# Opening phase rescheduled: V projections spread over more parts, new homes for the last h quad and block 1's operands, reordered hand-over to the main loop

A Trainium2 kernel in raw Bass, reviewed for correctness before it was run.

## The reference

~~~python
import numpy as np
import jax
import jax.numpy as jnp
def _softmax(x, axis=-1):
    return jax.nn.softmax(x, axis=axis)
def _gelu(x):
    return jax.nn.gelu(x, approximate=True)
def _silu(x):
    return jax.nn.silu(x)
def _sigmoid(x):
    return jax.nn.sigmoid(x)
def _layernorm(x, axis=-1, eps=1e-05):
    m = jnp.mean(x, axis=axis, keepdims=True)
    v = jnp.var(x, axis=axis, keepdims=True)
    return (x - m) / jnp.sqrt(v + eps)
def _scatter_add(tgt, idx, src, axis=0):
    return tgt.at[idx].add(src)
def _segment_sum(src, seg, n):
    return jax.ops.segment_sum(src, seg, n)
kernel_name = 'mk_adj_preln_d1_adj_r2_d87f23'
def setup_inputs(seed: int=0):
    np.random.seed(seed)
    _w = jnp.asarray
    def _rec_inputs():
        import jax
        import jax.numpy as jnp
        _gk = jax.random.key(seed)
        x = -0.0002928 + 1 * jax.random.normal(jax.random.fold_in(_gk, 1), (4096, 512), jnp.float32)
        _a = jax.random.bernoulli(jax.random.fold_in(_gk, 2), 0.000976562, (4096, 4096))
        _a = jnp.logical_or(_a, jnp.swapaxes(_a, -1, -2))
        _a = jnp.logical_or(_a, jnp.eye(4096, dtype=bool))
        _af = _a.astype(jnp.float32)
        adj = _af
        return (x, adj)
    x, adj = _rec_inputs()
    def _L0_gnn_setup():
        import jax, jax.numpy as jnp
        import numpy as np
        import math
        SENT_DIM = 512
        N_SENT = 2048
        key = jax.random.key(seed)
        ks = jax.random.split(key, 8)
        D = SENT_DIM
        s = 1.0 / math.sqrt(D)
        return {'sent_embed': jax.random.normal(ks[0], (N_SENT, D), dtype=jnp.float32), 'adj_tensor': jax.random.randint(ks[1], (N_SENT, N_SENT), 0, 2).astype(jnp.float32), 'W_q': jax.random.uniform(ks[2], (D, D), jnp.float32, -s, s), 'b_q': jax.random.uniform(ks[3], (D,), jnp.float32, -s, s), 'W_k': jax.random.uniform(ks[4], (D, D), jnp.float32, -s, s), 'b_k': jax.random.uniform(ks[5], (D,), jnp.float32, -s, s), 'W_v': jax.random.uniform(ks[6], (D, D), jnp.float32, -s, s), 'b_v': jax.random.uniform(ks[7], (D,), jnp.float32, -s, s)}
    _L0_gnn_all = _L0_gnn_setup()
    _L0_gnn_in = {k: v for k, v in _L0_gnn_all.items() if k in ('W_q', 'b_q', 'W_k', 'b_k', 'W_v', 'b_v')}
    del _L0_gnn_all
    return {'x': x, 'adj': adj, 'L0_gnn_W_q': _L0_gnn_in['W_q'], 'L0_gnn_b_q': _L0_gnn_in['b_q'], 'L0_gnn_W_k': _L0_gnn_in['W_k'], 'L0_gnn_b_k': _L0_gnn_in['b_k'], 'L0_gnn_W_v': _L0_gnn_in['W_v'], 'L0_gnn_b_v': _L0_gnn_in['b_v']}
def reference(x, adj, L0_gnn_W_q, L0_gnn_b_q, L0_gnn_W_k, L0_gnn_b_k, L0_gnn_W_v, L0_gnn_b_v):
    import jax
    import jax.numpy as jnp
    def _L0_gnn_ref(sent_embed, adj_tensor, W_q, b_q, W_k, b_k, W_v, b_v):
        import jax, jax.numpy as jnp
        import numpy as np
        import math
        SENT_DIM = 512
        N_SENT = 2048
        q = sent_embed @ W_q.T + b_q
        k = sent_embed @ W_k.T + b_k
        v = sent_embed @ W_v.T + b_v
        scale = 1.0 / math.sqrt(sent_embed.shape[-1])
        z = scale * (q @ k.T)
        spare_z = z * adj_tensor
        spare_z = jnp.where(spare_z == 0.0, jnp.asarray(-10000.0, spare_z.dtype), spare_z)
        attn = jax.nn.softmax(spare_z, axis=1)
        out = attn @ v
        return jax.nn.relu(out)
    h = jnp.maximum(_layernorm(x, axis=-1), 0.0)
    x = x + _L0_gnn_ref(h, adj, L0_gnn_W_q, L0_gnn_b_q, L0_gnn_W_k, L0_gnn_b_k, L0_gnn_W_v, L0_gnn_b_v)
    return x
_drawn_inputs = setup_inputs
def setup_inputs(seed=0):
    import zlib
    import numpy as np
    out = dict(_drawn_inputs(seed))
    spreads = {}
    factors = {'L0_gnn_W_q': 5.579,
     'L0_gnn_b_q': 8.0,
     'L0_gnn_W_k': 5.623,
     'L0_gnn_b_k': 8.0,
     'L0_gnn_b_v': 3.31}
    for name, (base, spread) in spreads.items():
        noise = np.random.default_rng([zlib.crc32(name.encode()), seed]).standard_normal(out[name].shape)
        drawn = base * np.exp(spread * noise) if base else spread * noise
        out[name] = jnp.asarray(drawn.astype(out[name].dtype))
    for name, factor in factors.items():
        out[name] = (out[name] * factor).astype(out[name].dtype)
    return out
~~~

## The kernel before

This version passed the check below.

Parts that the change does not touch are left out, as marked.

~~~python
from contextlib import ExitStack
import concourse.bass as bass
from concourse import mybir
F32 = mybir.dt.float32
F16 = mybir.dt.float16
I32 = mybir.dt.int32
ALU = mybir.AluOpType
ACT = mybir.ActivationFunctionType
AX_X = mybir.AxisListType.X
ABSMAX = bass.bass_isa.ReduceOp.absmax
P = 128
NODES = 4096
DIM = 512
KC = DIM // P
TILES = NODES // P
QW = 512
QH = QW // 2
QT = QW // P
BLOCKS = NODES // QW
PAIRS = TILES // 2
STEPS = BLOCKS * PAIRS
QUAD = 4
QUADS = TILES // QUAD
LEAD = 19
SLOTS = 20
ADJ_BUFS = 3
G_BUFS = 3
G_OPEN = 4
V_BUFS = 3
OPS = 7
A11, A12, A22, S1, S2, S3, S4, A21 = range(8)
T1, T3, T2, T4 = range(4)
CHUNK_ORDER = (0, 2, 1, 3)
EPS = 1e-5
SCALE = 1.0 / DIM ** 0.5
UNIT = 1.0e4
TINY = 1e-30
EXPONENT = 0x7F800000
WARM_UPS = 9
HEADROOM = (16.0, 4.0)
P_SCALE = 16384.0
LOG_P_SCALE = 9.70406052783923
HI_LO = ((0, 0), (0, 1), (1, 0))
def adj_preln_attention(nc, x, adj_t, wq, bq, wk, bk, wv_t, bv, out, g_dram, v_dram, h_dram):
    ctx = ExitStack()
    with ctx:
        def sb(name, shape, dt):
            return ctx.enter_context(nc.sbuf_tensor(name, shape, dt))
        def pb(name, shape, dt=F32):
            return ctx.enter_context(nc.psum_tensor(name, shape, dt))
        def sem(name):
            return ctx.enter_context(nc.semaphore(name))
        slots = sb("slots", [P, SLOTS, 2, QW], F32)
        g_buf = sb("g_buf", [P, G_BUFS, 2, OPS, 2, P], F16)
        v_buf = sb("v_buf", [P, V_BUFS, 2, 2, DIM], F16)
        h_buf = [sb(f"h_buf{u}", [P, 2, 2, KC, QW], F16) for u in range(2)]
        spare = sb("spare", [P, 4 * DIM], F32)
        adj_own = [sb(f"adj_own{u}", [P, 2, QW], F32) for u in range(ADJ_BUFS - 1)]
        p_buf = sb("p_buf", [P, 5, 2, QW], F16)
        o_rows = sb("o_rows", [P, QUAD, DIM], F32)
        run_min = sb("run_min", [P, 2, QW], F32)
        acc = sb("acc", [P, 2, QW], F32)
# ... lines 63 to 65 left out
        um_tmp = sb("um_tmp", [P, 2, QH], F32)
        dm_tmp = sb("dm_tmp", [P, 2, QH], F32)
        mm_tmp = sb("mm_tmp", [P, 2, QH], F32)
        bv_all = sb("bv_all", [P, DIM], F32)
        ident = sb("ident", [P, P], F32)
        zeros = sb("zeros", [P, P], F32)
        ones = sb("ones", [P, 1], F32)
        log_p = sb("log_p", [P, 1], F32)
        col_min = sb("col_min", [P, QT], F32)
        row_inv = sb("row_inv", [P, QT], F32)
        row_out = sb("row_out", [P, QT], F32)
        u_cols = sb("u_cols", [P, KC], F32)
        dots = sb("dots", [P, TILES], F32)
        c_all = sb("c_all", [P, TILES], F32)
        mag = [sb("mag_v", [P, KC], F32), sb("mag_m", [P, KC + 1], F32)]
        mag_all = [sb("mag_all_v", [P, KC], F32), sb("mag_all_m", [P, KC + 1], F32)]
# ... lines 82 to 99 left out
        wq_raw = in_slots(10, 2).rearrange("p (k n) -> p k n", k=KC)
        wv_pair = in_slots(16, 2).bitcast(F16).rearrange("p (s k n) -> p s k n", s=2, k=KC)
        m_pair = in_slots(18, 2).bitcast(F16).rearrange("p (s k n) -> p s k n", s=2, k=KC)
        g_stage = in_slots(14, 2).rearrange("p (o u n) -> p o u n", o=8, u=2)
        first_t_stage = in_slots(4, 2).rearrange("p (k n) -> p k n", k=KC)
        quad_third = in_slots(12, 2).bitcast(F16).rearrange("p (s k n) -> p s k n", s=2, k=KC)
        g_last = spare[:, :].bitcast(F16)[:, 0:2 * OPS * 2 * P].rearrange("p (s o j n) -> p s o j n", s=2, o=OPS, j=2)
        adj_buf = [adj_own[0][:, :, :], adj_own[1][:, :, :],
                   spare[:, 0:2 * QW].rearrange("p (t n) -> p t n", t=2)]
        x_rows = spare[:, 2 * QW:4 * QW].rearrange("p (t n) -> p t n", t=2)
        x_tail = run_min
        p_hi = [p_buf[:, u, :, :] for u in range(3)]
        p_lo = [p_buf[:, 3 + u, :, :] for u in range(2)]
        x_quad = [o_rows[:, :, :],
                  p_buf[:, 0:4, :, :].rearrange("p a t n -> p (a t n)").bitcast(F32).rearrange("p (t n) -> p t n", t=QUAD)]
        normal = [acc[:, u, :] for u in range(2)]
        w_all = floor_b[:, :]
        dot_waste = half_min
        u_row = half_min[0:1, :]
        bq_wide = row_acc[:, :].rearrange("p (k n) -> p k n", k=KC)
        a_bank = [pb(f"za{u}", [P, QW]) for u in range(2)]
        b_bank = pb("zb", [P, QW])
        d_bank = pb("zd", [P, QW])
        o_bank = [pb(f"o{t}", [P, DIM]) for t in range(QT)]
        m_bank = [a_bank[0], a_bank[1], b_bank, d_bank]
        hT_bank = [o_bank[u][:, :].rearrange("p (k n) -> p k n", k=KC) for u in range(2)]
        gT_bank = o_bank[3]
        w_bank, bq_bk_bank, u_bank = o_bank[3], o_bank[2][:, 0:1], o_bank[2][:, KC:2 * KC]
        u_row_bank = o_bank[1][0:1, :]
        def v_bank(t):
            return o_bank[3] if t == 1 or t == 3 else o_bank[2]
        wv_loaded = sem("wv_loaded")
        wk_loaded = sem("wk_loaded")
# ... lines 133 to 224 left out
        def slot(i):
            return slots[:, i % SLOTS, :, :]
        def g_of(i):
            if i < PAIRS and i % G_OPEN == G_OPEN - 1:
                return g_last
            return g_buf[:, i % G_OPEN if i < PAIRS else i % G_BUFS, :, :, :, :]
        def quad_h(q):
            if q == 0:
                return h_buf[0][:, 0, :, :, :]
            return (h_buf[1][:, 1, :, :, :], h_buf[1][:, 0, :, :, :], quad_third)[(q - 1) % 3]
        def block_h(s):
            return h_buf[s % 2][:, 0, :, :, :]
        def block_t(s):
            return h_buf[s % 2][:, 1, :, :, :].rearrange("p s k (j n) -> p s k j n", j=2)
        def h_loads(s):
            return (s + s % 2) // 2
        def adj_slot(i):
            return i % 2 if i < PAIRS else (i - PAIRS) % ADJ_BUFS
        def adj_loads(i):
            if i < PAIRS:
                return i // 2 + 1
            return (i - PAIRS) // ADJ_BUFS + 1 + (PAIRS // 2 if adj_slot(i) < 2 else 0)
        def seen(i):
            return (PAIRS - 1) * (i // PAIRS) + i % PAIRS
        def added(i):
            return (PAIRS - 1) * (i // PAIRS) + max(i % PAIRS, 1)
        def opening_pair(k):
            g, i = k // QUAD, k % QUAD
            pair = 2 * (g - 2) + i // 2
            return pair if i % 2 == 1 and 0 <= pair < PAIRS else -1
        PARTS = QUAD * (QUADS + 2) + 1
        block = ctx.enter_context(nc.Block())
        @block.sync
        def _(sp):
            x_quads = x.rearrange("(g t p) d -> g p t d", t=QUAD, p=P)
            out_quads = out.rearrange("(g t p) d -> g p t d", t=QUAD, p=P)
            def load_x(q):
                if q >= 2:
                    sp.wait_ge(normed, QUAD * (q - 2) + QUAD)
                sp.dma_start(x_quad[q % 2], x_quads[q]).then_inc(x_loaded[q % 2], 16)
            def load_adj(i):
                if i < PAIRS:
                    if i >= 2:
                        sp.wait_ge(weighted, i - 1)
                elif i < PAIRS + 2:
                    sp.wait_ge(weighted, i - 1)
                elif i == PAIRS + 2:
                    sp.wait_ge(za_ready, 4 * PAIRS)
                else:
                    sp.wait_ge(weighted, i - ADJ_BUFS + 1)
                sp.dma_start(adj_buf[adj_slot(i)], adj_t[i // PAIRS, i % PAIRS]).then_inc(adj_loaded[adj_slot(i)], 16)
            def load_g(i):
                if i < PAIRS + G_BUFS:
                    sp.wait_ge(za_ready, 4 * (PAIRS - 1))
                else:
                    sp.wait_ge(za_ready, 4 * (i - G_BUFS) + 4)
                sp.dma_start(g_buf[:, i % G_BUFS, :, :, :, :], g_dram[i % PAIRS]).then_inc(g_loaded[i % G_BUFS], 16)
            def load_v(n):
                if n < V_BUFS:
                    sp.wait_ge(v_stored[n], 16 * ((PAIRS - 1 - n) // V_BUFS + 1))
                else:
                    sp.wait_ge(o_done, QT * (n - V_BUFS) + QT)
                sp.dma_start(v_buf[:, n % V_BUFS, :, :, :], v_dram[n % PAIRS]).then_inc(v_loaded[n % V_BUFS], 16)
            def load_h(s):
                if s == 1:
                    sp.wait_ge(gT_ready, KC * 5 + KC)
                    sp.wait_ge(h_stored[1], 16 * 2)
                    sp.wait_ge(h_stored[0], 16)
                else:
                    sp.wait_ge(za_ready, 4 * (PAIRS * (s - 1)))
                sp.dma_start(block_h(s), h_dram[s]).then_inc(h_loaded[s % 2], 16)
            def load_x_rows(s, a):
                if a == 0 and s > 0:
                    sp.wait_ge(finished, QUAD * s)
                if a == 2:
                    sp.wait_ge(finished, QUAD * s + 2)
                sp.dma_start(x_rows, x_quads[s][:, a:a + 2, :]).then_inc(x_back, 16)
            def store_v(j):
                sp.wait_ge(v_lo_ready, 2 * j + 2)
                sp.dma_start(v_dram[j], v_buf[:, j % V_BUFS, :, :, :]).then_inc(v_stored[j % V_BUFS], 16)
# ... lines 305 to 307 left out
            def store_h(q):
                sp.wait_ge(h_lo_ready, QUAD * q + QUAD)
                sp.dma_start(h_dram[q], quad_h(q)).then_inc(h_stored[(q - 1) % 3], 16)
            def store_out(s, a):
                sp.wait_ge(finished, QUAD * s + a + 2)
                sp.dma_start(out_quads[s][:, a:a + 2, :], o_rows[:, a:a + 2, :]).then_inc(stored[a // 2], 16)
            for j, b in enumerate((bq, bk)):
                sp.dma_start(b_cols[:, j, :], b.rearrange("(k p) -> p k", p=P),
# ... lines 316 to 320 left out
            load_x(1)
            sp.dma_start(bv_all[:, :], bv.rearrange("(o n) -> o n", o=1).partition_broadcast(P)
                         .rearrange("p o n -> p (o n)")).then_inc(bv_loaded, 16)
            load_x(2)
            load_adj(0)
            load_adj(1)
            for g in range(QUADS + 2):
                if 1 <= g < QUADS:
                    store_h(g)
                if 1 <= g <= QUADS:
                    store_v(2 * g - 1)
                if g >= 2:
                    store_g(2 * (g - 2))
                    store_g(2 * (g - 2) + 1)
                if g == QUADS - 1:
                    load_h(1)
                if 2 <= 2 * g - 3 < PAIRS:
                    load_adj(2 * g - 3)
                if g < QUADS:
                    store_v(2 * g)
                if g + 3 < QUADS:
                    load_x(g + 3)
                if 2 <= 2 * g - 2 < PAIRS:
                    load_adj(2 * g - 2)
            for u in range(G_OPEN):
                sp.wait_ge(g_stored[u], 16 * PAIRS // G_OPEN)
            load_g(PAIRS)
            load_g(PAIRS + 1)
            load_adj(PAIRS)
            for n in range(-3, STEPS):
                s, j = n // PAIRS, n % PAIRS
# ... lines 352 to 355 left out
                if n + LEAD + 1 < STEPS:
                    load_adj(n + LEAD + 1)
                if j == 0 and s + 2 < BLOCKS:
                    load_h(s + 2)
# ... lines 360 to 370 left out
            for t in range(QT):
                sp.wait_ge(finished, QUAD * last + t + 1)
                sp.dma_start(out_quads[last][:, t, :], o_rows[:, t, :]).then_inc(stored[t], 16)
            sp.wait_ge(stored[0], 16 * BLOCKS)
            sp.wait_ge(stored[1], 16 * BLOCKS)
# ... lines 376 to 378 left out
        def _(pool):
            nc.gpsimd.memset(zeros[:, :], 0.0).then_inc(zeros_ready, 1)
            nc.gpsimd.memset(ident[:, :], 0.0).then_inc(ident_zero, 1)
            nc.gpsimd.memset(ones[:, :], 1.0).then_inc(ones_ready, 1)
            nc.gpsimd.memset(log_p[:, :], LOG_P_SCALE).then_inc(ones_ready, 1)
            pool.wait_ge(ident_zero, 1)
            nc.gpsimd.affine_select(out=ident[:, :], in_=ident[:, :], compare_op=ALU.not_equal, fill=1.0,
# ... lines 386 to 391 left out
        def _(pe):
            def transpose_h(t):
                pe.wait_ge(normed, t + 1)
                if t >= 2:
                    pe.wait_ge(h_lo_ready, t - 1)
# ... lines 397 to 399 left out
            def project_v(t):
                pe.wait_ge(h_lo_ready, t + 1)
                pe.wait_ge(wv_lo_ready, KC)
                if t == 1:
                    pe.wait_ge(w_copied, 1)
                elif t == 0:
                    pe.wait_ge(u_copied, 1)
                elif t >= 4:
                    pe.wait_ge(v_lo_ready, t)
                else:
                    pe.wait_ge(v_lo_ready, t - 1)
                h = quad_h(t // QUAD)
                span = slice(t % QUAD * P, (t % QUAD + 1) * P)
                for k in range(KC):
                    for m, (a, b) in enumerate(HI_LO):
                        mm = pe.matmul(v_bank(t)[:, :], h[:, a, k, span], wv_pair[:, b, k, :],
                                       start=(k == 0 and m == 0), stop=(k == KC - 1 and m == 2))
                mm.then_inc(v_ready, 1)
            def project_g(q, i):
                pe.wait_ge(h_lo_ready, QUAD * q + QUAD)
                pe.wait_ge(m_lo_ready, KC)
                if q == 0 and i == 0:
                    pe.wait_ge(v_lo_ready, 4)
                else:
                    pe.wait_ge(g_copied, KC * q + i)
                h, c = quad_h(q), CHUNK_ORDER[i]
                for k in range(KC):
                    for m, (a, b) in enumerate(HI_LO):
                        mm = pe.matmul(gT_bank[:, :], m_pair[:, a, k, c * P:(c + 1) * P], h[:, b, k, :],
                                       start=(k == 0 and m == 0), stop=(k == KC - 1 and m == 2))
                mm.then_inc(gT_ready, 1)
            def of_h(s, half, cols):
                return [[block_h(s)[:, b, 2 * half + j, cols * QH:(cols + 1) * QH] for j in range(2)] for b in range(2)]
            def of_t(s, k):
                return [[block_t(s)[:, b, k, j, :] for j in range(2)] for b in range(2)]
            def product(i, bank, op, right, fresh):
# ... lines 436 to 440 left out
                return mm
            def scores(i, piece):
                s, j = i // PAIRS, i % PAIRS
                a = a_bank[i % 2]
# ... lines 445 to 494 left out
            def turn_min(s, bank):
                pe.wait_ge(half_min_ready, s + 1)
                if s == 0:
                    pe.wait_ge(v_lo_ready, TILES)
                else:
                    pe.wait_ge(c12_copied, min(PAIRS * s + PAIRS + 1, STEPS))
                for b in range(QT):
                    mm = pe.transpose(bank[:, b * P:(b + 1) * P], half_min[:, b * P:(b + 1) * P], ident[:, :])
                mm.then_inc(min_turned, 1)
            def widen_min(s, bank):
                pe.wait_ge(col_min_ready, s + 1)
                if s == 0:
                    pe.wait_ge(g_copied, KC * QUADS)
                for b in range(QT):
                    mm = pe.transpose(bank[:, b * P:(b + 1) * P], col_min[:, b:b + 1].to_broadcast([P, P]),
# ... lines 510 to 553 left out
            for k in range(PARTS):
                g, i = k // QUAD, k % QUAD
                begun, ended = opening_pair(k), opening_pair(k - 1)
                if begun >= 0:
                    scores(begun, 0)
                if ended >= 0:
                    scores(ended, 2)
                if g < QUADS:
                    project_v(k)
                if begun >= 0:
                    scores(begun, 1)
                if ended >= 0:
                    scores(ended, 3)
                if g + 1 < QUADS:
                    transpose_h(k + QUAD)
                if 1 <= g <= QUADS:
                    project_g(g - 1, i)
            for i in (PAIRS, PAIRS + 1):
                for piece in range(4):
                    scores(i, piece)
            turn_min(0, o_bank[2])
            scores(PAIRS + 2, 0)
            scores(PAIRS + 2, 1)
            widen_min(0, o_bank[3])
            scores(PAIRS + 2, 2)
            scores(PAIRS + 2, 3)
            for n in range(STEPS):
                s, j = n // PAIRS, n % PAIRS
                more = n + LEAD < STEPS
                if more:
                    scores(n + LEAD, 0)
                if j == PAIRS - 1:
                    sum_rows(s)
# ... lines 587 to 589 left out
                if more:
                    scores(n + LEAD, 1)
                weigh_v(n, 1)
                if j == PAIRS - 2 and s + 1 < BLOCKS:
# ... lines 594 to 601 left out
        def _(act):
# ... lines 603 to 606 left out
            def normalise(t):
                act.wait_ge(rstd_ready, t // QUAD + 1)
                if t >= 2:
                    act.wait_ge(hT_ready, t - 1)
                    act.wait_ge(dots_done, t - 1)
                nc.scalar.activation(normal[t % 2], x_quad[t // QUAD % 2][:, t % QUAD, :], ACT.Relu,
                                     bias=shift[:, t:t + 1], scale=rstd[:, t:t + 1]).then_inc(normed, 1)
            def high_h(t):
                q = t // QUAD
                act.wait_ge(hT_ready, t + 1)
                if q >= 4 and t % QUAD == 0:
                    act.wait_ge(gT_ready, KC * (q - 3) + KC)
                    act.wait_ge(h_stored[(q - 1) % 3], 16 * ((q - 1) // 3))
                nc.scalar.copy(quad_h(q)[:, 0, :, t % QUAD * P:(t % QUAD + 1) * P], hT_bank[t % 2][:, :, :]
                               ).then_inc(h_hi_ready, 1)
            def high_v(t):
                j = t // 2
                act.wait_ge(v_ready, t + 1)
                if j >= V_BUFS:
                    act.wait_ge(v_stored[j % V_BUFS], 16 * (j // V_BUFS))
                nc.scalar.copy(v_buf[:, j % V_BUFS, t % 2, 0, :], v_bank(t)[:, :]).then_inc(v_hi_ready, 1)
            def copy_g(q, i):
                c = CHUNK_ORDER[i]
                act.wait_ge(gT_ready, KC * q + i + 1)
                act.wait_ge(g_lo_ready, 4 * q + 2 * (i // 2))
                to = g_stage[:, A11:A21 + 1:A21 - A11, :, :] if i % 2 == 0 else g_stage[:, A12:A22 + 1, :, :]
                nc.scalar.activation(to.rearrange("p t u n -> p u t n"),
                                     gT_bank[:, :].rearrange("p (u t n) -> p u t n", u=2, t=2),
# ... lines 635 to 639 left out
                    if j == 0 and pair >= G_OPEN:
                        act.wait_ge(za_ready, 4 * (pair - G_OPEN) + 4)
                        act.wait_ge(g_stored[pair % G_OPEN], 16 * (pair // G_OPEN))
                    nc.scalar.copy(g_of(pair)[:, 0, :, j, :], g_stage[:, 0:OPS, u, :]).then_inc(g_hi_ready, 1)
            def high_t(s, k):
                if s == 1:
                    act.wait_ge(gT_ready, KC * QUADS)
                    act.wait_ge(h_stored[0], 16 * 3)
                act.wait_ge(t_seq, 8 * s + (3, 5, 6, 8)[k])
                stage = first_t_stage if s == 0 else o_rows
                nc.scalar.copy(block_t(s)[:, 0, k, :, :].rearrange("p j n -> p (j n)"), stage[:, k, :]
                               ).then_inc(t_hi_ready, 1)
            def key_term(i, t):
                k = 2 * (i % PAIRS) + t
                return c_all[:, k:k + 1]
            def copy_m1(i):
                act.wait_ge(za_ready, 4 * i + 1)
# ... lines 657 to 686 left out
            def copy_c12(i):
# ... lines 688 to 690 left out
                nc.scalar.activation(slot(i)[:, 0, QH:QW], a_bank[i % 2][:, 0:QH], ACT.Identity, bias=key_term(i, 0),
                                     scale=kappa[:, 0:1]).then_inc(c12_copied, 1)
            def exp(n):
                act.wait_ge(lowered, n + 1)
                nc.scalar.activation(slot(n), slot(n), ACT.Exp, bias=log_p[:, 0:1], scale=-UNIT
                                     ).then_inc(p_ready, 1)
            def high_p(n):
# ... lines 698 to 700 left out
                nc.scalar.copy(p_hi[n % 3], slot(n)).then_inc(p_hi_ready, 1)
            def copy_floor(s, bank):
                act.wait_ge(min_wide, s + 1)
                if s > 0:
# ... lines 705 to 737 left out
            for k in range(PARTS):
                g, i = k // QUAD, k % QUAD
                begun, ended = opening_pair(k), opening_pair(k - 1)
                if begun >= 0:
                    copy_m1(begun)
# ... lines 743 to 746 left out
                if k == 1:
                    high_m(0)
                    high_m(1)
                if k == 2:
                    high_m(2)
                    high_m(3)
                if g < QUADS:
                    high_v(k)
                if begun >= 0:
                    copy_u2(begun)
                    copy_m7(begun)
                if ended >= 0:
                    copy_c12(ended)
                if i == 2 and 1 <= g <= QUADS:
                    high_g(g - 1, 0)
                if i == 0 and 2 <= g <= QUADS + 1:
                    high_g(g - 2, 1)
                if g + 1 < QUADS:
                    high_h(k + QUAD)
                if k in (5, 6):
                    high_t(0, 2 * (k - 5))
                    high_t(0, 2 * (k - 5) + 1)
                if k in (36, 37):
                    high_t(1, 2 * (k - 36))
                    high_t(1, 2 * (k - 36) + 1)
                if i == 2 and g + 2 < QUADS:
                    square_root(g + 2)
                if k + QUAD + 1 < TILES:
                    normalise(k + QUAD + 1)
                if 1 <= g <= QUADS:
                    copy_g(g - 1, i)
            for n in range(-3, STEPS):
# ... lines 779 to 785 left out
                    copy_o(s - 1, 3)
                if more:
                    copy_m1(n + LEAD)
                    copy_m2(n + LEAD)
                if soon and not first:
                    exp(n + 2)
                if more:
                    copy_u2(n + LEAD)
                    copy_m7(n + LEAD)
                if first:
                    copy_floor(s + 1, a_bank[0])
                if n == -1:
                    copy_floor(0, o_bank[3])
                if soon and not first:
                    high_p(n + 2)
                if s >= 0 and s + 2 < BLOCKS:
                    if j == 9:
                        high_t(s + 2, 0)
                    if j == 10:
                        high_t(s + 2, 1)
                        high_t(s + 2, 2)
                    if j == 11:
                        high_t(s + 2, 3)
                if more:
                    copy_u4(n + LEAD)
                    copy_d(n + LEAD)
                if n == -1:
                    exp(0)
                    high_p(0)
                    exp(1)
                    high_p(1)
                if first:
                    exp(n + 2)
                    high_p(n + 2)
                if j == PAIRS - 1 and s >= 0:
# ... lines 821 to 825 left out
        def _(dve):
# ... lines 827 to 843 left out
            def row_stats(t):
                q = t // QUAD
                if t % QUAD == 0:
                    dve.wait_ge(x_loaded[q % 2], 16 * (q // 2 + 1))
                    if q > 0:
                        dve.wait_ge(aggregated, QUAD * q)
                v.bn_stats(stats[:, t % QUAD, :], x_quad[q % 2][:, t % QUAD, :]).then_inc(stats_ready, 1)
            def aggregate(t):
                dve.wait_ge(stats_ready, t + 1)
# ... lines 853 to 876 left out
            def row_dot(t):
                dve.wait_ge(normed, t + 1)
                dve.wait_ge(w_copied, 1)
                if t:
# ... lines 881 to 888 left out
            def low_h(t):
# ... lines 890 to 892 left out
                v.tensor_tensor(h[:, 1, :, span], hT_bank[t % 2][:, :, :], h[:, 0, :, span], ALU.subtract
                                ).then_inc(h_lo_ready, 1)
            def low_v(t):
                dst = v_buf[:, t // 2 % V_BUFS, t % 2, :, :]
                dve.wait_ge(v_hi_ready, t + 1)
# ... lines 898 to 912 left out
                for u in range(2):
                    g = g_of(2 * q + u)
                    dve.wait_ge(g_hi_ready, 4 * q + 2 * j + u + 1)
                    v.tensor_tensor(g[:, 1, :, j, :], g_stage[:, 0:OPS, u, :], g[:, 0, :, j, :], ALU.subtract
                                    ).then_inc(g_lo_ready, 1)
            def combine_t(s, part):
                stage = (first_t_stage if s == 0 else o_rows).rearrange("p k (j n) -> p k j n", j=2)
                h, done = block_h(s), 8 * s
                def whole(half, cols):
                    return [h[:, b, 2 * half:2 * half + 2, cols * QH:(cols + 1) * QH] for b in range(2)]
                if part == 0:
                    if s == 0:
                        dve.wait_ge(h_lo_ready, QUAD)
                    else:
                        dve.wait_ge(h_loaded[s % 2], 16 * h_loads(s))
                    if s == 1:
                        dve.wait_ge(normed, TILES - QUAD)
                    if s >= 3:
                        dve.wait_ge(stored[0], 16 * (s - 2))
                    hi, lo = whole(0, 0)
                    v.tensor_tensor(stage[:, T1, :, :], hi, lo, ALU.add).then_inc(t_seq, 1)
                    hi, lo = whole(0, 1)
                    v.tensor_tensor(stage[:, T3, :, :], hi, lo, ALU.add).then_inc(t_seq, 1)
                if part == 1:
                    if s >= 3:
                        dve.wait_ge(stored[1], 16 * (s - 2))
                    dve.wait_ge(t_seq, done + 2)
                    v.tensor_tensor(stage[:, T1, :, :], stage[:, T3, :, :], stage[:, T1, :, :], ALU.subtract
                                    ).then_inc(t_seq, 1)
                    hi, lo = whole(1, 1)
                    v.tensor_tensor(stage[:, T2, :, :], hi, lo, ALU.add).then_inc(t_seq, 1)
                if part == 2:
                    dve.wait_ge(t_seq, done + 4)
                    v.tensor_tensor(stage[:, T3, :, :], stage[:, T2, :, :], stage[:, T3, :, :], ALU.subtract
                                    ).then_inc(t_seq, 1)
                    v.tensor_tensor(stage[:, T2, :, :], stage[:, T2, :, :], stage[:, T1, :, :], ALU.subtract
                                    ).then_inc(t_seq, 1)
                if part == 3:
                    hi, lo = whole(1, 0)
                    v.tensor_tensor(stage[:, T4, :, :], hi, lo, ALU.add).then_inc(t_seq, 1)
                    dve.wait_ge(t_seq, done + 7)
                    v.tensor_tensor(stage[:, T4, :, :], stage[:, T4, :, :], stage[:, T2, :, :], ALU.subtract
                                    ).then_inc(t_seq, 1)
            def low_t(s, k):
                stage = first_t_stage if s == 0 else o_rows
                t = block_t(s)[:, :, k, :, :].rearrange("p s j n -> p s (j n)")
                dve.wait_ge(t_hi_ready, KC * s + k + 1)
                v.tensor_tensor(t[:, 1, :], stage[:, k, :], t[:, 0, :], ALU.subtract).then_inc(t_lo_ready, 1)
            def add_c11(i):
                dve.wait_ge(m1_copied, i + 1)
                dve.wait_ge(m2_copied, i + 1)
                if i >= SLOTS:
                    dve.wait_ge(summed, added(i - SLOTS))
                v.tensor_tensor(slot(i)[:, 0, 0:QH], mm_tmp[:, 0, :], mm_tmp[:, 1, :], ALU.add).then_inc(c11_added, 1)
            def add_c2(i):
                dve.wait_ge(u2_copied, i + 1)
                dve.wait_ge(m7_copied, i + 1)
# ... lines 970 to 979 left out
            def negate(i):
                dve.wait_ge(weighted, i + 1)
                v.scalar_tensor_tensor(out=slot(i), in0=slot(i), scalar=0.0, in1=slot(i),
                                       op0=ALU.is_equal, op1=ALU.subtract).then_inc(negated, 1)
            def see_min(i):
                j = i % PAIRS
                dve.wait_ge(negated, i + 1)
# ... lines 987 to 990 left out
                elif j > 1:
                    dve.wait_ge(min_seen, seen(i - 1))
                    v.tensor_tensor(run_min[:, :, :], run_min[:, :, :], slot(i), ALU.min).then_inc(min_seen, 1)
            def halve_min(s):
                dve.wait_ge(min_seen, seen(PAIRS * s + PAIRS - 1))
                v.tensor_tensor(half_min[:, :], run_min[:, 0, :], run_min[:, 1, :], ALU.min
                                ).then_inc(half_min_ready, 1)
            def columns_min(s, bank):
                dve.wait_ge(min_turned, s + 1)
                v.tensor_reduce(col_min[:, :], bank[:, :].rearrange("p (b n) -> p b n", b=QT), AX_X, ALU.min
                                ).then_inc(col_min_ready, 1)
            def lower(n):
                s, j = n // PAIRS, n % PAIRS
                dve.wait_ge(floor_ready, s + 1)
                dve.wait_ge(min_seen, seen(n + 1) if j == 0 else seen(n))
                v.tensor_tensor(slot(n), slot(n), floor_b[:, :].unsqueeze(1).to_broadcast([P, 2, QW]), ALU.subtract
                                ).then_inc(lowered, 1)
# ... lines 1008 to 1106 left out
            for k in range(PARTS + 2):
# ... lines 1108 to 1110 left out
                if whole >= 0:
                    add_c2(whole)
                if i == 3 and g + 2 < QUADS:
                    quad_rstd(g + 2)
                if i == 2 and 1 <= g <= QUADS:
                    combine_g(g - 1, 0)
                if i == 0 and 2 <= g <= QUADS + 1:
                    combine_g(g - 2, 1)
                if k == 0:
# ... lines 1120 to 1122 left out
                if k == 1:
                    low_m(0)
                    low_m(1)
                if k == 2:
                    low_m(2)
                    low_m(3)
                if g < QUADS:
                    low_v(k)
                if i == 2 and 1 <= g <= QUADS:
                    low_g(g - 1, 0)
                if i == 0 and 2 <= g <= QUADS + 1:
                    low_g(g - 2, 1)
                if g + 1 < QUADS:
                    low_h(k + QUAD)
                if half >= 0:
                    add_c11(half)
                if whole >= 0:
                    weigh(whole)
                if k + QUAD < TILES:
                    row_dot(k + QUAD)
                if whole >= 0:
                    negate(whole)
                if seen_pair >= 0:
                    see_min(seen_pair)
                if k in (4, 5):
                    combine_t(0, 2 * (k - 4))
                    combine_t(0, 2 * (k - 4) + 1)
                if k in (6, 7):
                    low_t(0, 2 * (k - 6))
                    low_t(0, 2 * (k - 6) + 1)
                if 32 <= k < 36:
                    combine_t(1, k - 32)
                if k in (37, 38):
                    low_t(1, 2 * (k - 37))
                    low_t(1, 2 * (k - 37) + 1)
                if i == 1 and g + 2 < QUADS:
                    for t in range(QUAD):
                        row_stats(QUAD * (g + 2) + t)
                    for t in range(QUAD):
                        aggregate(QUAD * (g + 2) + t)
                    quad_var(g + 2)
                if i == 3 and g + 1 < QUADS:
                    key_terms(g + 1)
            add_c11(PAIRS)
            add_c2(PAIRS)
            halve_min(0)
            weigh(PAIRS)
            add_c11(PAIRS + 1)
            negate(PAIRS)
            see_min(PAIRS)
            add_c2(PAIRS + 1)
            columns_min(0, o_bank[2])
            weigh(PAIRS + 1)
            add_c11(PAIRS + 2)
            negate(PAIRS + 1)
            lower(0)
            add_c2(PAIRS + 2)
            lower(1)
            see_min(PAIRS + 1)
            low_p(0)
            for n in range(STEPS):
                s, j = n // PAIRS, n % PAIRS
                first = j == PAIRS - 2 and s + 1 < BLOCKS
                i = n + LEAD
                more, scored = i < STEPS, i - 1 < STEPS
                if first:
                    halve_min(s + 1)
                elif n + 2 < STEPS:
                    lower(n + 2)
                if scored:
                    weigh(i - 1)
# ... lines 1194 to 1197 left out
                if first:
                    columns_min(s + 1, a_bank[0])
                if scored:
                    negate(i - 1)
# ... lines 1202 to 1235 left out
_INS = ["x", "adj", "L0_gnn_W_q", "L0_gnn_b_q", "L0_gnn_W_k", "L0_gnn_b_k", "L0_gnn_W_v", "L0_gnn_b_v"]
def kernel(**inputs):
# ... lines 1238 to 1246 left out
    for name in _INS:
        a = _np.ascontiguousarray(laid[name])
        arrays[f"in_{name}"] = a
        args.append(nc.dram_tensor(f"in_{name}", a.shape, _mybir.dt.from_np(a.dtype), kind="ExternalInput").ap())
    out = nc.dram_tensor("out", (NODES, DIM), F32, kind="ExternalOutput").ap()
    g_dram = nc.dram_tensor("g_dram", (PAIRS, P, 2, OPS, 2, P), F16, kind="Internal").ap()
    v_dram = nc.dram_tensor("v_dram", (PAIRS, P, 2, 2, DIM), F16, kind="Internal").ap()
    h_dram = nc.dram_tensor("h_dram", (QUADS, P, 2, KC, QW), F16, kind="Internal").ap()
# ... lines 1255 to 1258 left out
~~~

## The change

The opening phase has crowded parts while the last nine parts carry no V projection. The change skips V in eight busy parts (`NO_V`) and lets the 32 tiles run on to part 39. It moves quad 7 into `o_rows` and block 1's combination stage into `x_quad[1]`, so that block 1's operands can be built from part 28 instead of 32. The exp table is touched early, and the minimum, floor and first exp steps are reordered so that the main loop starts sooner.

~~~diff
--- before.py
+++ after.py
@@ -30,8 +30,11 @@
 OPS = 7
 A11, A12, A22, S1, S2, S3, S4, A21 = range(8)
 T1, T3, T2, T4 = range(4)
 CHUNK_ORDER = (0, 2, 1, 3)
+PARTS = QUAD * (QUADS + 2) + 1
+NO_V = (5, 7, 11, 15, 19, 23, 27, 31)
+V_PARTS = [k for k in range(PARTS) if k not in NO_V][:TILES]
 EPS = 1e-5
 SCALE = 1.0 / DIM ** 0.5
 UNIT = 1.0e4
 TINY = 1e-30
@@ -68,8 +71,9 @@
         mm_tmp = sb("mm_tmp", [P, 2, QH], F32)
         bv_all = sb("bv_all", [P, DIM], F32)
         ident = sb("ident", [P, P], F32)
         zeros = sb("zeros", [P, P], F32)
+        exp_first = sb("exp_first", [P, 1], F32)
         ones = sb("ones", [P, 1], F32)
         log_p = sb("log_p", [P, 1], F32)
         col_min = sb("col_min", [P, QT], F32)
         row_inv = sb("row_inv", [P, QT], F32)
@@ -111,8 +115,10 @@
         p_hi = [p_buf[:, u, :, :] for u in range(3)]
         p_lo = [p_buf[:, 3 + u, :, :] for u in range(2)]
         x_quad = [o_rows[:, :, :],
                   p_buf[:, 0:4, :, :].rearrange("p a t n -> p (a t n)").bitcast(F32).rearrange("p (t n) -> p t n", t=QUAD)]
+        quad_last = o_rows.rearrange("p t n -> p (t n)").bitcast(F16).rearrange("p (s k n) -> p s k n", s=2, k=KC)
+        second_t_stage = x_quad[1]
         normal = [acc[:, u, :] for u in range(2)]
         w_all = floor_b[:, :]
         dot_waste = half_min
         u_row = half_min[0:1, :]
@@ -230,13 +236,17 @@
             return g_buf[:, i % G_OPEN if i < PAIRS else i % G_BUFS, :, :, :, :]
         def quad_h(q):
             if q == 0:
                 return h_buf[0][:, 0, :, :, :]
+            if q == QUADS - 1:
+                return quad_last
             return (h_buf[1][:, 1, :, :, :], h_buf[1][:, 0, :, :, :], quad_third)[(q - 1) % 3]
         def block_h(s):
-            return h_buf[s % 2][:, 0, :, :, :]
+            return h_buf[s % 2][:, s % 2, :, :, :]
         def block_t(s):
-            return h_buf[s % 2][:, 1, :, :, :].rearrange("p s k (j n) -> p s k j n", j=2)
+            return h_buf[s % 2][:, 1 - s % 2, :, :, :].rearrange("p s k (j n) -> p s k j n", j=2)
+        def t_stage(s):
+            return (first_t_stage, second_t_stage)[s] if s < 2 else o_rows
         def h_loads(s):
             return (s + s % 2) // 2
         def adj_slot(i):
             return i % 2 if i < PAIRS else (i - PAIRS) % ADJ_BUFS
@@ -251,9 +261,10 @@
         def opening_pair(k):
             g, i = k // QUAD, k % QUAD
             pair = 2 * (g - 2) + i // 2
             return pair if i % 2 == 1 and 0 <= pair < PAIRS else -1
-        PARTS = QUAD * (QUADS + 2) + 1
+        def v_tile(k):
+            return V_PARTS.index(k) if k in V_PARTS else -1
         block = ctx.enter_context(nc.Block())
         @block.sync
         def _(sp):
             x_quads = x.rearrange("(g t p) d -> g p t d", t=QUAD, p=P)
@@ -286,11 +297,11 @@
                     sp.wait_ge(o_done, QT * (n - V_BUFS) + QT)
                 sp.dma_start(v_buf[:, n % V_BUFS, :, :, :], v_dram[n % PAIRS]).then_inc(v_loaded[n % V_BUFS], 16)
             def load_h(s):
                 if s == 1:
-                    sp.wait_ge(gT_ready, KC * 5 + KC)
-                    sp.wait_ge(h_stored[1], 16 * 2)
-                    sp.wait_ge(h_stored[0], 16)
+                    sp.wait_ge(gT_ready, KC * 4 + KC)
+                    sp.wait_ge(v_ready, QUAD * 4 + QUAD)
+                    sp.wait_ge(h_stored[0], 16 * 2)
                 else:
                     sp.wait_ge(za_ready, 4 * (PAIRS * (s - 1)))
                 sp.dma_start(block_h(s), h_dram[s]).then_inc(h_loaded[s % 2], 16)
             def load_x_rows(s, a):
@@ -323,26 +334,23 @@
                          .rearrange("p o n -> p (o n)")).then_inc(bv_loaded, 16)
             load_x(2)
             load_adj(0)
             load_adj(1)
-            for g in range(QUADS + 2):
-                if 1 <= g < QUADS:
+            for k in range(PARTS + 2):
+                g, i = k // QUAD, k % QUAD
+                if i == 0 and 1 <= g < QUADS:
                     store_h(g)
-                if 1 <= g <= QUADS:
-                    store_v(2 * g - 1)
-                if g >= 2:
+                if k - 1 in V_PARTS and v_tile(k - 1) % 2 == 1:
+                    store_v(v_tile(k - 1) // 2)
+                if i == 1 and 2 <= g < QUADS + 2:
                     store_g(2 * (g - 2))
                     store_g(2 * (g - 2) + 1)
-                if g == QUADS - 1:
+                if k == 25:
                     load_h(1)
-                if 2 <= 2 * g - 3 < PAIRS:
-                    load_adj(2 * g - 3)
-                if g < QUADS:
-                    store_v(2 * g)
-                if g + 3 < QUADS:
+                if i == 3 and g + 3 < QUADS:
                     load_x(g + 3)
-                if 2 <= 2 * g - 2 < PAIRS:
-                    load_adj(2 * g - 2)
+                if opening_pair(k - 2) >= 0 and opening_pair(k - 2) + 2 < PAIRS:
+                    load_adj(opening_pair(k - 2) + 2)
             for u in range(G_OPEN):
                 sp.wait_ge(g_stored[u], 16 * PAIRS // G_OPEN)
             load_g(PAIRS)
             load_g(PAIRS + 1)
@@ -403,9 +411,9 @@
                 if t == 1:
                     pe.wait_ge(w_copied, 1)
                 elif t == 0:
                     pe.wait_ge(u_copied, 1)
-                elif t >= 4:
+                elif t >= 5:
                     pe.wait_ge(v_lo_ready, t)
                 else:
                     pe.wait_ge(v_lo_ready, t - 1)
                 h = quad_h(t // QUAD)
@@ -557,25 +565,27 @@
                 if begun >= 0:
                     scores(begun, 0)
                 if ended >= 0:
                     scores(ended, 2)
-                if g < QUADS:
-                    project_v(k)
+                if v_tile(k) >= 0:
+                    project_v(v_tile(k))
+                if g + 1 < QUADS:
+                    transpose_h(k + QUAD)
                 if begun >= 0:
                     scores(begun, 1)
                 if ended >= 0:
                     scores(ended, 3)
-                if g + 1 < QUADS:
-                    transpose_h(k + QUAD)
                 if 1 <= g <= QUADS:
                     project_g(g - 1, i)
-            for i in (PAIRS, PAIRS + 1):
-                for piece in range(4):
-                    scores(i, piece)
+            for piece in range(4):
+                scores(PAIRS, piece)
+            for piece in range(3):
+                scores(PAIRS + 1, piece)
             turn_min(0, o_bank[2])
+            scores(PAIRS + 1, 3)
             scores(PAIRS + 2, 0)
+            widen_min(0, o_bank[3])
             scores(PAIRS + 2, 1)
-            widen_min(0, o_bank[3])
             scores(PAIRS + 2, 2)
             scores(PAIRS + 2, 3)
             for n in range(STEPS):
                 s, j = n // PAIRS, n % PAIRS
@@ -613,11 +623,15 @@
                                      bias=shift[:, t:t + 1], scale=rstd[:, t:t + 1]).then_inc(normed, 1)
             def high_h(t):
                 q = t // QUAD
                 act.wait_ge(hT_ready, t + 1)
-                if q >= 4 and t % QUAD == 0:
-                    act.wait_ge(gT_ready, KC * (q - 3) + KC)
-                    act.wait_ge(h_stored[(q - 1) % 3], 16 * ((q - 1) // 3))
+                if 4 <= q < QUADS - 1:
+                    act.wait_ge(v_ready, t - 3 * QUAD + 1)
+                    if t % QUAD == 0:
+                        act.wait_ge(gT_ready, KC * (q - 3) + KC)
+                        act.wait_ge(h_stored[(q - 1) % 3], 16 * ((q - 1) // 3))
+                if t == QUAD * (QUADS - 1):
+                    act.wait_ge(normed, t)
                 nc.scalar.copy(quad_h(q)[:, 0, :, t % QUAD * P:(t % QUAD + 1) * P], hT_bank[t % 2][:, :, :]
                                ).then_inc(h_hi_ready, 1)
             def high_v(t):
                 j = t // 2
@@ -642,12 +656,13 @@
                         act.wait_ge(g_stored[pair % G_OPEN], 16 * (pair // G_OPEN))
                     nc.scalar.copy(g_of(pair)[:, 0, :, j, :], g_stage[:, 0:OPS, u, :]).then_inc(g_hi_ready, 1)
             def high_t(s, k):
                 if s == 1:
-                    act.wait_ge(gT_ready, KC * QUADS)
-                    act.wait_ge(h_stored[0], 16 * 3)
+                    act.wait_ge(gT_ready, KC * 5 + KC)
+                    act.wait_ge(v_ready, QUAD * 5 + QUAD)
+                    act.wait_ge(h_stored[1], 16 * 2)
                 act.wait_ge(t_seq, 8 * s + (3, 5, 6, 8)[k])
-                stage = first_t_stage if s == 0 else o_rows
+                stage = t_stage(s)
                 nc.scalar.copy(block_t(s)[:, 0, k, :, :].rearrange("p j n -> p (j n)"), stage[:, k, :]
                                ).then_inc(t_hi_ready, 1)
             def key_term(i, t):
                 k = 2 * (i % PAIRS) + t
@@ -749,10 +764,10 @@
                     high_m(1)
                 if k == 2:
                     high_m(2)
                     high_m(3)
-                if g < QUADS:
-                    high_v(k)
+                if v_tile(k) >= 0:
+                    high_v(v_tile(k))
                 if begun >= 0:
                     copy_u2(begun)
                     copy_m7(begun)
                 if ended >= 0:
@@ -765,11 +780,13 @@
                     high_h(k + QUAD)
                 if k in (5, 6):
                     high_t(0, 2 * (k - 5))
                     high_t(0, 2 * (k - 5) + 1)
-                if k in (36, 37):
-                    high_t(1, 2 * (k - 36))
-                    high_t(1, 2 * (k - 36) + 1)
+                if 29 <= k < 33:
+                    high_t(1, k - 29)
+                if k == 36:
+                    act.wait_ge(ones_ready, 2)
+                    nc.scalar.activation(exp_first[:, :], log_p[:, :], ACT.Exp)
                 if i == 2 and g + 2 < QUADS:
                     square_root(g + 2)
                 if k + QUAD + 1 < TILES:
                     normalise(k + QUAD + 1)
@@ -788,15 +805,17 @@
                     copy_m1(n + LEAD)
                     copy_m2(n + LEAD)
                 if soon and not first:
                     exp(n + 2)
+                if n == -1:
+                    copy_floor(0, o_bank[3])
                 if more:
                     copy_u2(n + LEAD)
                     copy_m7(n + LEAD)
+                if n == -1:
+                    exp(0)
                 if first:
                     copy_floor(s + 1, a_bank[0])
-                if n == -1:
-                    copy_floor(0, o_bank[3])
                 if soon and not first:
                     high_p(n + 2)
                 if s >= 0 and s + 2 < BLOCKS:
                     if j == 9:
@@ -809,9 +828,8 @@
                 if more:
                     copy_u4(n + LEAD)
                     copy_d(n + LEAD)
                 if n == -1:
-                    exp(0)
                     high_p(0)
                     exp(1)
                     high_p(1)
                 if first:
@@ -915,9 +933,9 @@
                     dve.wait_ge(g_hi_ready, 4 * q + 2 * j + u + 1)
                     v.tensor_tensor(g[:, 1, :, j, :], g_stage[:, 0:OPS, u, :], g[:, 0, :, j, :], ALU.subtract
                                     ).then_inc(g_lo_ready, 1)
             def combine_t(s, part):
-                stage = (first_t_stage if s == 0 else o_rows).rearrange("p k (j n) -> p k j n", j=2)
+                stage = t_stage(s).rearrange("p k (j n) -> p k j n", j=2)
                 h, done = block_h(s), 8 * s
                 def whole(half, cols):
                     return [h[:, b, 2 * half:2 * half + 2, cols * QH:(cols + 1) * QH] for b in range(2)]
                 if part == 0:
@@ -925,9 +943,9 @@
                         dve.wait_ge(h_lo_ready, QUAD)
                     else:
                         dve.wait_ge(h_loaded[s % 2], 16 * h_loads(s))
                     if s == 1:
-                        dve.wait_ge(normed, TILES - QUAD)
+                        dve.wait_ge(normed, TILES)
                     if s >= 3:
                         dve.wait_ge(stored[0], 16 * (s - 2))
                     hi, lo = whole(0, 0)
                     v.tensor_tensor(stage[:, T1, :, :], hi, lo, ALU.add).then_inc(t_seq, 1)
@@ -953,9 +971,9 @@
                     dve.wait_ge(t_seq, done + 7)
                     v.tensor_tensor(stage[:, T4, :, :], stage[:, T4, :, :], stage[:, T2, :, :], ALU.subtract
                                     ).then_inc(t_seq, 1)
             def low_t(s, k):
-                stage = first_t_stage if s == 0 else o_rows
+                stage = t_stage(s)
                 t = block_t(s)[:, :, k, :, :].rearrange("p s j n -> p s (j n)")
                 dve.wait_ge(t_hi_ready, KC * s + k + 1)
                 v.tensor_tensor(t[:, 1, :], stage[:, k, :], t[:, 0, :], ALU.subtract).then_inc(t_lo_ready, 1)
             def add_c11(i):
@@ -1125,10 +1143,10 @@
                     low_m(1)
                 if k == 2:
                     low_m(2)
                     low_m(3)
-                if g < QUADS:
-                    low_v(k)
+                if v_tile(k) >= 0:
+                    low_v(v_tile(k))
                 if i == 2 and 1 <= g <= QUADS:
                     low_g(g - 1, 0)
                 if i == 0 and 2 <= g <= QUADS + 1:
                     low_g(g - 2, 1)
@@ -1149,13 +1167,12 @@
                     combine_t(0, 2 * (k - 4) + 1)
                 if k in (6, 7):
                     low_t(0, 2 * (k - 6))
                     low_t(0, 2 * (k - 6) + 1)
-                if 32 <= k < 36:
-                    combine_t(1, k - 32)
-                if k in (37, 38):
-                    low_t(1, 2 * (k - 37))
-                    low_t(1, 2 * (k - 37) + 1)
+                if 28 <= k < 32:
+                    combine_t(1, k - 28)
+                if 30 <= k < 34:
+                    low_t(1, k - 30)
                 if i == 1 and g + 2 < QUADS:
                     for t in range(QUAD):
                         row_stats(QUAD * (g + 2) + t)
                     for t in range(QUAD):
@@ -1163,24 +1180,23 @@
                     quad_var(g + 2)
                 if i == 3 and g + 1 < QUADS:
                     key_terms(g + 1)
             add_c11(PAIRS)
+            halve_min(0)
             add_c2(PAIRS)
-            halve_min(0)
             weigh(PAIRS)
+            columns_min(0, o_bank[2])
             add_c11(PAIRS + 1)
             negate(PAIRS)
-            see_min(PAIRS)
             add_c2(PAIRS + 1)
-            columns_min(0, o_bank[2])
             weigh(PAIRS + 1)
+            lower(0)
             add_c11(PAIRS + 2)
             negate(PAIRS + 1)
-            lower(0)
-            add_c2(PAIRS + 2)
-            lower(1)
             see_min(PAIRS + 1)
             low_p(0)
+            lower(1)
+            add_c2(PAIRS + 2)
             for n in range(STEPS):
                 s, j = n // PAIRS, n % PAIRS
                 first = j == PAIRS - 2 and s + 1 < BLOCKS
                 i = n + LEAD
~~~

## The check

The check is the build for the chip, then a run in the instruction-level simulator with its race detector on. The run must end, and the outputs must be finite and agree with the reference within bounds. The ways it can end:

A. it passes
B. a data race: two accesses to the same memory (SBUF, PSUM or DRAM) that nothing orders, a PSUM bank conflict among them
C. a semaphore race: a wait that different increments can meet, or an increment or clear that is not ordered with a wait and can change what the wait sees
D. deadlock or hang: instructions wait on each other for ever, whether the build finds the cycle, the simulator stops, or the run times out
E. NaN or inf turns up in an output or on the way
F. wrong values: finite, but they differ from the reference by more than the check allows
G. a read of memory that was never written or still holds another tile's data, or an access out of bounds
H. the build refuses the kernel: no space, an operand or instruction that the hardware rules do not allow, or a check of the builder such as low-precision accumulation
I. the chip stops the program with an error

## The review, before the run

**Schedule in numbers.** `PARTS` = 41. `V_PARTS` drops eight parts, so part 32 runs tile 24, part 35 runs tile 27 and part 39 runs tile 31. Before the change, tile t ran in part t. Every h quad after quad 0 must now stay intact longer for `project_v`.

**Lifetimes of the h quads.**
- Quads 1 to 3, replaced by quads 4 to 6: `act.wait_ge(v_ready, t - 3 * QUAD + 1)` covers the same column span. Safe.
- Quad 4 (`h_buf[1][:, 1]`), replaced by `block_h(1)`: `load_h(1)` waits for `gT_ready` 20, `v_ready` 20 and `h_stored[0]` 32. Safe.
- Quad 5 (`h_buf[1][:, 0]`), replaced by `block_t(1)`: `high_t(1, 0)` waits for `gT_ready` 24, `v_ready` 24 and `h_stored[1]` 32. ACT waits in part 29 for PE's part 30. Tile 23 needs only `v_lo_ready` 23, and `high_v(22)` comes before that wait, so there is no cycle.
- Quad 7 (`o_rows`): `act.wait_ge(normed, t)` with t = 28 covers the last reads of x quad 6.
- Quad 6 (`quad_third`, `in_slots(12, 2)`): this lifetime does not close.

**Quad 6 in slots 12 and 13.** The high half is 4·512 fp16 = 4096 bytes, exactly slot 12. The low half is slot 13. `project_v(24..27)` now reads them in parts 32 to 35, whereas tile 27 used to run in part 27.

`opening_pair(33)` is 12, so PE starts `scores(12, 0)` in part 33. In part 34 ACT runs `high_v(26)` and then `copy_c12(12)`. That copy writes `slot(i)[:, 0, QH:QW]`, bytes 1024 to 2047 of slot 12, which is the high k=1 chunk for all 512 columns. `project_v(27)` reads columns 384 to 511 of that chunk in part 35.

The only v-tile waits ACT has passed by then reach `v_ready` 27. `project_v(27)` itself waits for `v_lo_ready` 27, which says nothing about `copy_c12(12)`.

On DVE, `add_c11(12)` writes `slot(i)[:, 0, 0:QH]`, the high k=0 chunk, after waiting only for `m1_copied` and `m2_copied`. It needs only early pieces of pair 12, and no v-tile wait was added to it. If it runs in part 33 it also conflicts with `project_v(26)`.

The diff adds v-tile waits for quads 1 to 5 and none for this one. The old waits could rely on tile 27 being finished in part 27. PE reading and ACT or DVE writing the same bytes are therefore unordered. The likely values are fp32 score bits read as fp16. This place deserves the least trust.

**The store of quad 7.** The wait for `h_stored[0]` at 48 was in `high_t(1)` and is gone. No shown line now orders `store_h(7)`'s read of `o_rows` before `combine_t(2, ...)` writes it, or its write of `h_dram[7]` before `load_h(7)`, by a wait on `h_stored[0]`. This is a second suspect of the same kind, later in time.

**Checked and found safe.**
- V banks: tile 4 follows tile 2 in `o_bank[2]`, so `v_lo_ready` 3 suffices. Tile 3 in `o_bank[3]` is drained before `project_g(0, 0)` by `v_lo_ready` 4.
- `wv_pair` (slots 16, 17): pair 16 is scored after tile 31 and its copies follow `high_v(31)`.
- `second_t_stage`: `normed` at `TILES` covers x quad 7. `high_p(0)` comes after DVE's `low_t(1)`, through `lowered`.
- `t_seq` thresholds 11, 13, 14 and 16 are reached in parts 1 to 3, in DVE parts 29 to 31.
- SP: all 16 `store_v`, 16 `store_g` and adjacency loads up to pair 15 are issued within `PARTS + 2` trips.
- Hand-over: `columns_min` needs `turn_min`, which follows `scores(17, 2)`. `lower(0)` needs `copy_floor(0)`, which needs `add_c11(17)`, already issued. There is no cycle.
- Dropping `see_min(PAIRS)` removes only a wait, since j = 0 adds nothing to `min_seen`.
- Shapes: `quad_last` is 4096 fp16 in 8 KiB. `exp_first` adds 4 bytes of payload per partition and is never read.

**Chances.** A 5%, B 82%, C 1%, D 3%, E 3%, F 3%, G 1%, H 1%, I 1%.

Forecast: B

## The result

The version failed with a data race.

~~~text
RaceCondition: Single-core race (core 0)
WRITE(slots) without proper synchronization with prior op READ(slots) which is PE instruction #1424, but this WRITE is only synchronized with PE instructions through #1399.
Prior Instruction I-2765 :  PE Matmult wait:S[v_lo_ready]>=27 out=[dt.float32@o2_set:[[512, 128], [1, 512]]] in=[dt.float16@slots_set+32768:[[40960, 128], [1, 512]], dt.float16@slots_set+24960:[[40960, 128], [1, 128]]] start_tensor_calc=True stop_tensor_calc=False tile_size=(128, 128) tile_position=(0, 0) 
Current Instruction I-16778 : DVE TensorTensor wait:S[m2_copied]>=13 out=[dt.float32@slots_set+12288:[[20480, 128], [1, 256]]] in=[dt.float32@mm_tmp_set:[[512, 128], [1, 256]], dt.float32@mm_tmp_set+256:[[512, 128], [1, 256]]] op=AluOpType.add  update:S[c11_added]++1
~~~

## The repair

A later version passed the same check. Against the failing version:

~~~diff
--- before.py
+++ after.py
@@ -26,19 +26,19 @@
 ADJ_BUFS = 3
 G_BUFS = 3
 G_OPEN = 4
 V_BUFS = 3
 OPS = 7
 A11, A12, A22, S1, S2, S3, S4, A21 = range(8)
 T1, T3, T2, T4 = range(4)
 CHUNK_ORDER = (0, 2, 1, 3)
 PARTS = QUAD * (QUADS + 2) + 1
-NO_V = (5, 7, 11, 15, 19, 23, 27, 31)
+NO_V = (5, 7, 11, 15, 19, 23, 35, 37)
 V_PARTS = [k for k in range(PARTS) if k not in NO_V][:TILES]
 EPS = 1e-5
 SCALE = 1.0 / DIM ** 0.5
 UNIT = 1.0e4
 TINY = 1e-30
 EXPONENT = 0x7F800000
 WARM_UPS = 9
 HEADROOM = (16.0, 4.0)
 P_SCALE = 16384.0
@@ -775,20 +775,20 @@
                 if i == 2 and 1 <= g <= QUADS:
                     high_g(g - 1, 0)
                 if i == 0 and 2 <= g <= QUADS + 1:
                     high_g(g - 2, 1)
                 if g + 1 < QUADS:
                     high_h(k + QUAD)
                 if k in (5, 6):
                     high_t(0, 2 * (k - 5))
                     high_t(0, 2 * (k - 5) + 1)
-                if 29 <= k < 33:
-                    high_t(1, k - 29)
+                if 30 <= k < 34:
+                    high_t(1, k - 30)
                 if k == 36:
                     act.wait_ge(ones_ready, 2)
                     nc.scalar.activation(exp_first[:, :], log_p[:, :], ACT.Exp)
                 if i == 2 and g + 2 < QUADS:
                     square_root(g + 2)
                 if k + QUAD + 1 < TILES:
                     normalise(k + QUAD + 1)
                 if 1 <= g <= QUADS:
                     copy_g(g - 1, i)
@@ -1164,20 +1164,20 @@
                     see_min(seen_pair)
                 if k in (4, 5):
                     combine_t(0, 2 * (k - 4))
                     combine_t(0, 2 * (k - 4) + 1)
                 if k in (6, 7):
                     low_t(0, 2 * (k - 6))
                     low_t(0, 2 * (k - 6) + 1)
                 if 28 <= k < 32:
                     combine_t(1, k - 28)
-                if 30 <= k < 34:
-                    low_t(1, k - 30)
+                if 31 <= k < 35:
+                    low_t(1, k - 31)
                 if i == 1 and g + 2 < QUADS:
                     for t in range(QUAD):
                         row_stats(QUAD * (g + 2) + t)
                     for t in range(QUAD):
                         aggregate(QUAD * (g + 2) + t)
                     quad_var(g + 2)
                 if i == 3 and g + 1 < QUADS:
                     key_terms(g + 1)
             add_c11(PAIRS)
~~~

## Which parts matter

Each of these was run through the same check:

- only the part of the repair at lines 35 to 35 (from `NO_V = (5, 7, 11, 15, 19, 23, 27, 31)`) of the failing version: passed the check
- only the part of the repair at lines 784 to 785 (from `if 29 <= k < 33:`) of the failing version: failed with a data race, as before
- only the part of the repair at lines 1173 to 1174 (from `if 30 <= k < 34:`) of the failing version: failed with a data race, as before

## Why

**The fault.** The failing version sets `NO_V = (5, 7, 11, 15, 19, 23, 27, 31)`. All eight skipped parts lie below part 34, so tile 26 falls to part 34 and tile 27 to part 35. Both belong to quad 6, which lives in `quad_third = in_slots(12, 2)`. The score pairs 12 and 13 later take over that memory as their slots.

**Reading the message.**
- A slot is 2·512 = 1024 fp32 elements. The write starts at 12288 = 12·1024 and covers 256 elements. With `m2_copied` at 13 it is `add_c11(12)` writing `slot(i)[:, 0, 0:QH]`.
- In fp16 a slot is 2048 elements, so slot 12 starts at 24576. The read starts at 24960, which is 384 further on: column 384 of the high k=0 chunk, 128 wide.
- Column 384 is 3·128, the fourth tile of the quad. `v_lo_ready` at 27 gives t = 27, and the other operand, at 32768 = 16·2048, is the start of `wv_pair`. This is the first matmul of `project_v(27)`.
- The write covers fp16 elements 24576 to 25087 and the read 24960 to 25087, so the read lies wholly inside the write.

**Why nothing orders them.** `opening_pair(33)` is 12, so pair 12's scores begin in PE part 33, ahead of `project_v(27)` in part 35. `add_c11` waits for `m1_copied` and `m2_copied`; the message shows that PE is known only through #1399, while the matmul is #1424.

The first wait shown on DVE that is tied to the end of `project_v(27)` is the one in `low_v(27)`, in part 35. Within a part `low_v` stands before `add_c11(half)`. Had the add stood in part 35 or later, it would have been ordered. The message names the matmul as the prior op, and it needed `v_lo_ready` 27, raised by `low_v(26)` in part 34, which points to part 34 for the add. The lines that set `half` are left out.

Before the change, tile 27 ran in part 27. PE works in order, so any score of pair 12 implied that PE had finished reading quad 6.

**The repair.** With `NO_V = (5, 7, 11, 15, 19, 23, 35, 37)` six skipped parts precede part 33, so tile 27 runs in part 33. A chain now exists: `project_v(27)` raises `v_ready` to 28, `high_v(27)` waits for it and raises `v_hi_ready` to 28, and `low_v(27)` waits for that in DVE part 33. It then stands ahead of `add_c11(12)` in DVE's queue, whether the add is in part 33 or 34.

The same move puts `high_v(27)` ahead of `copy_c12(12)` in ACT's queue. By the same count, and unless a left-out line of `copy_c12` holds it back, that copy was exposed too, on the k=1 chunk. No message names it, and it was not run alone.

The repair is a cure: the last projection from quad 6 now finishes before the writers named above start. No wait was added; the safety rests on which part each tile falls in.

**What has nothing to do with it.** The shifts of `high_t(1, ...)` to parts 30 to 33 and of `low_t(1, ...)` to parts 31 to 34 each left the same kind of race when run alone. The `NO_V` line alone passed.

**Not settled.** `copy_m1` shows `act.wait_ge(za_ready, 4 * i + 1)`, but the left-out lines hide what `copy_m2` waits for, and what PE instruction #1399 is. An explicit wait in `add_c11`, keeping the first schedule, was not run.

## On a chip

Yes, if the add lands before the matmul reads: tile 27 of V would then be built in part from fp32 score bits taken as fp16, and no line shown would catch it; if all the reads of that chunk come first, this pair of accesses does no harm. The message names the first matmul as the prior op. This rests on the code, and on the Trainium skill's page "Trainium Architecture — The Big Picture", which says that engines run in parallel and meet only through semaphores.

## The review in hindsight

The forecast was right, with the right buffer and tile, and with the reported writer as one of the two it named. The deciding step was to carry the new part numbers through to the quads' last readers, "tile 27 used to run in part 27", and to set them against `opening_pair(33)` = 12. It then asked, for quads 1 to 6, whether a v-tile wait had been added, and found none for quad 6.

It led with `copy_c12(12)` on ACT. The tool reported its second writer, `add_c11(12)` on DVE, in the k=0 chunk. On the lines shown both follow from one late tile, though no message named the copy.

Its second suspect was not borne out by the check. It said of quad 7 that "No shown line now orders" `store_h(7)` against the later use of `o_rows` and `h_dram[7]` by a wait on `h_stored[0]`. The repair leaves those lines alone, and the run with only the `NO_V` line passed with the race detector on.

## What to carry to other kernels

When a reader is moved to a later trip, list every buffer it reads and find the next writer of those bytes, above all when the buffer borrows memory from a later phase. An ordering that held only because the reader came earlier in its engine's queue may have no wait of its own to mark it, and a change of schedule can remove it without touching either access. Convert the tool's offsets into slot, chunk and column: here, with the semaphore waits in the message, they named both the tile and the pair. A repair made by placement alone, as here, must be checked again whenever the table of parts changes.
